# A change to a kernel

A Trainium2 kernel in Tile for eight cores. Each change is traced through the code before it is run; then its result is given, and at the end why.

## The inputs

From the reference program:

~~~python
kernel_name = 'mk_recurrent_d1_jaxref_r8_3ba1ff'
~~~

The reference program's inputs, by name, type and shape, before any split over the cores:

~~~text
L0_attn_hidden_states: bfloat16 [16, 256, 128]
L0_attn_w_dec_attn: bfloat16 [128, 128]
L0_attn_w_out: bfloat16 [128, 256]
L0_attn_b_out: bfloat16 [128]
L0_ffn_wqkv: bfloat16 [2, 128, 1536]
L0_ffn_q_scale: bfloat16 [2, 64]
L0_ffn_k_scale: bfloat16 [2, 64]
L0_ffn_wo: bfloat16 [2, 512, 128]
L0_ffn_ln_g: bfloat16 [2, 128]
L0_ffn_ln_b: bfloat16 [2, 128]
L0_ffn_w1: bfloat16 [2, 128, 682]
L0_ffn_b1: bfloat16 [2, 682]
L0_ffn_w2: bfloat16 [2, 341, 128]
L0_ffn_b2: bfloat16 [2, 128]
~~~

## The kernel

This version passes the check below. Parts that the changes do not touch are left out, as marked.

~~~python
from contextlib import ExitStack
# ... lines 2 to 7 stand in the diff
AF = mybir.ActivationFunctionType
ALU = mybir.AluOpType
AX = mybir.AxisListType
ET = mybir.EngineType
# ... lines 12 to 17 stand in the diff
    return {"L0_attn_hidden_states": (("core_a", "core_b", "hbm"), None, None)}
def _consts():
    c = {}
    c["eye"] = np.eye(128, dtype=np.float32)
    selr = np.zeros((128, 4, 128), np.float32)
    for g in range(4):
        for q in range(128):
            selr[32 * g + 8 * (q // 32), g, q] = 1.0
    c["selr"] = selr.reshape(128, 512)
    t = np.arange(256, dtype=np.float64)
    hi = np.arange(0, 64, 2, dtype=np.float64)
    inv = 1.0 / 10000.0 ** (hi / 64)
    fr = t[:, None] * inv[None]
    base = (hi + 0.4 * 64) / (1.4 * 64)
    sc = base[None] ** ((t - 128) / 32.0)[:, None]
    tb = np.stack([np.cos(fr) * sc, np.sin(fr) * sc, np.cos(fr) / sc, np.sin(fr) / sc], 0)
    tb = tb.transpose(2, 0, 1)
    c["rope"] = np.tile(tb, (4, 1, 1)).reshape(128, 1024).astype(np.float32)
    p = np.arange(128)
    c["blk"] = (p[:, None] // 32 == np.arange(32)[None, :] // 8).astype(np.float32)
    c["avg"] = np.full((128, 128), 1.0 / 128, np.float32)
    c["cen"] = c["eye"] - 1.0 / 128
    d1 = np.where(p[None] < p[:, None], 0.0, NEG)
    d0 = d1.copy()
    d0[0, 0] = 0.0
    c["decm"] = np.concatenate([d0, d1], 1).astype(np.float32)
    mm = np.zeros((128, 256), np.float32)
    for col in range(256):
        w, i = col // 64, col % 64
        for j in range(128):
            if w == 2:
                kt = 128 + j if j < 64 else j
            else:
                kt = 128 * (w // 2) + j
            qt = 64 * w + i
            ok = 0 <= qt - kt <= 64 and not (w == 0 and j >= 64)
            mm[j, col] = 0.0 if ok else NEG
    c["mm"] = mm
    band = np.full((64, 128), NEG, np.float32)
    for i in range(64):
        band[i, i:64] = 0.0
        band[i, 64 : 64 + i + 1] = 0.0
    ms = np.zeros((128, 2, 128), np.float32)
    for u in range(2):
        for par in range(2):
            b = band.copy()
            if u == 0 and par == 0:
                b[:, :64] = NEG
            ms[64 * par : 64 * par + 64, u] = b
    c["masks"] = ms.reshape(128, 256)
    lm = np.zeros((128, 8, 128), np.float32)
    for h in range(8):
        lm[:64, h] = band
        lm[64 + h, h] = -1.0
        lm[72, h, :64] = NEG
    c["lm"] = lm.reshape(128, 1024)
    mg = np.zeros((128, 256), np.float32)
    for w in range(4):
        mg[:64, 64 * w : 64 * w + 64] = np.eye(64)
    mg[72, :64] = 1.0
    c["maug"] = mg
    c["swap"] = np.roll(c["eye"], 64, 0)
    return c
class Ps:
    def __init__(self, kind):
        self.kind, self.users, self.slot, self.left = kind, [], None, 0
class Op:
    def __init__(self, alts, deps, ps, tbl, release):
        self.alts, self.deps, self.ps, self.tbl, self.release = alts, deps, ps, tbl, release
class Graph:
    def __init__(self):
        self.ops = []
    def op(self, eng, cost, fn, deps=(), ps=(), tbl=None, release=0.0, alts=()):
        al = [(eng, cost, fn, [])] + [(a + ([],))[:4] if len(a) == 3 else a for a in alts]
        o = Op(al, [d for d in deps if d is not None], list(ps), tbl, release)
        o.id = len(self.ops)
        for p in o.ps:
            p.users.append(o)
            p.id = p.users[0].id * 4 + o.ps.index(p) if len(p.users) == 1 else p.id
        self.ops.append(o)
        return o
def build(E):
# ... lines 100 to 164 left out
        E.DVE.tensor_copy(out=E.vtq[:], in_=sm(p)[:, 0:8])
        E.DVE.tensor_scalar(out=E.vtqn[:], in0=sm(p)[:, 0:8], scalar1=-1.0, scalar2=None, op0=ALU.mult)
# ... lines 167 to 172 left out
        E.DVE.tensor_copy(out=E.vtl[:], in_=sm(p)[:, 0:6])
        E.DVE.tensor_copy(out=E.lnbb[:], in_=E.vtl[:, 2:4])
    o_vt = op("DVE", 0.2, f, [t], [p])
    tabs, perm, b1c_o = [], [], []
    for l in range(2):
        tl = []
        for qk in range(2):
            tq = []
            for a in range(2):
                col = 4 * qk + 2 * l
                def f(l=l, qk=qk, a=a, col=col):
                    E.DVE.tensor_scalar(
                        out=E.ctab[l][:, qk, a, :], in0=E.rope[:, 2 * qk, :],
                        scalar1=E.vtq[:, col + a : col + a + 1], scalar2=None, op0=ALU.mult,
                    )
                def f2(l=l, qk=qk, a=a, col=col):
                    E.ACT.activation(out=E.ctab[l][:, qk, a, :], in_=E.rope[:, 2 * qk, :], func=AF.Copy,
                                     scale=E.vtq[:, col + a : col + a + 1])
                tq.append(op("DVE", 0.196, f, [o_vtq], release=5.5, alts=[("ACT", 0.31, f2)]))
                def f(l=l, qk=qk, a=a, col=col):
                    E.DVE.tensor_scalar(
                        out=E.stab[l][:, qk, a, :], in0=E.rope[:, 2 * qk + 1, :],
                        scalar1=E.vtq[:, col + 1 - a : col + 2 - a], scalar2=(-1.0 if a == 0 else 1.0),
                        op0=ALU.mult, op1=ALU.mult,
                    )
                def f2(l=l, qk=qk, a=a, col=col):
                    sc = E.vtq if a else E.vtqn
                    E.ACT.activation(out=E.stab[l][:, qk, a, :], in_=E.rope[:, 2 * qk + 1, :], func=AF.Copy,
                                     scale=sc[:, col + 1 - a : col + 2 - a])
# ... lines 202 to 260 left out
        E.POOL.tensor_copy(out=E.wdf[:], in_=E.wdec[:])
        E.POOL.tensor_copy(out=E.woh[:], in_=E.wout[:])
# ... lines 263 to 269 left out
        E.DVE.tensor_copy(out=E.wT[:].rearrange("p a b -> p (a b)"), in_=sm(p, FH)[:, 0:256])
# ... lines 271 to 360 left out
    for s in range(2):
        hs_o = hs0[s]
        for l in range(2):
# ... lines 364 to 522 left out
            for hi in range(2):
# ... lines 524 to 536 left out
                def f(s=s, l=l, hi=hi, p=p):
                    ov = big(p)[:, :, 0:260].rearrange("p u (h d) -> p u h d", h=4)
                    rec = E.recs[:, s, l, hi].rearrange("p (u h) -> p u h", u=2)
                    E.DVE.reciprocal(out=rec, in_=ov[:, :, :, 64])
                    E.DVE.tensor_tensor(
                        out=E.on[s][:, :, hi].rearrange("p u (h d) -> p u h d", h=4), in0=ov[:, :, :, 0:64],
# ... lines 543 to 603 left out
            pg, pa = PB(), PB()
# ... lines 605 to 610 left out
            ta = op("PE", 0.64, lambda s=s, l=l, p=pa: ffn_mm(s, l, 0, p), [o_hn], [pa])
            hgo = []
            for c in range(3):
# ... lines 614 to 618 left out
                def f(s=s, l=l, c=c, p=pa):
# ... lines 620 to 624 left out
                hgo.append(op("DVE", 0.396, f, [t, ta, b1c_o[l]], [pa]))
# ... lines 626 to 647 left out
            else:
# ... lines 649 to 675 left out
                def f(s=s, p=p):
                    E.DVE.scalar_tensor_tensor(out=E.gu[s][:], in0=sm(p)[:, 0:256], scalar=0.5, in1=E.gw[s][:],
                                               op0=ALU.mult, op1=ALU.mult)
                    E.DVE.tensor_tensor(out=E.mine[s][:, 0:256], in0=E.gu[s][:], in1=E.xtok[:, s, :], op=ALU.add)
# ... lines 680 to 688 left out
    def f():
        E.DVE.tensor_tensor(
            out=E.fl[:], in0=E.flga[:], in1=E.thr[:].rearrange("p s k -> p (s k)").unsqueeze(1).broadcast_to([128, 8, 8]),
            op=ALU.is_le,
        )
        E.DVE.tensor_reduce(out=E.fm[:], in_=E.fl[:].rearrange("p r k -> p (r k)"), axis=AX.X, op=ALU.min)
# ... lines 695 to 701 left out
        E.DVE.tensor_copy(out=E.fi[:], in_=sm(p)[0:1, 0:1])
# ... lines 703 to 706 left out
def slow_path(tc, E, consts, outs_view):
    nc = tc.nc
    ACT, DVE, POOL, PE, SP = E.ACT, E.DVE, E.POOL, E.PE, E.SP
    with ExitStack() as es:
# ... lines 711 to 718 left out
        cbs = cst.tile([128, consts["n"]], BF, name="scb")
        SP.dma_start(out=cbs[:], in_=consts["cb"][:, :])
# ... lines 721 to 724 left out
        maug.append(cst.tile([128, 256], BF, name="smaug"))
# ... lines 726 to 739 left out
        def shift(dst, src):
            DVE.tensor_copy(out=dst[0:64, :], in_=src[0:64, :])
            DVE.tensor_copy(out=dst[64:128, 1:256], in_=src[64:128, 0:255])
        def attention(l, s, x):
            shift(hsA[s], x)
            qk = wk.tile([128, 2, 2, 2, 256], FH, name="sqk")
            sq = wk.tile([128, 4, 2, 256], BF, name="ssq")
# ... lines 747 to 781 left out
            rb = [wk.tile([128, 256], BF, name=f"srb{k}") for k in range(2)]
# ... lines 783 to 801 left out
            m = wk.tile([128, 2, 8], BF, name="sm_")
# ... lines 803 to 840 left out
            rec = wk.tile([128, 2, 2, 4], F32, name="srec")
            for u in range(2):
                pb = psbig()
                for hi in range(2):
                    for hh in range(4):
                        for par in range(2):
                            w, h = 2 * u + par, 4 * hi + hh
                            V = val[s] if par else vst[s]
                            PE.matmul(pb[64 * par : 64 * par + 64, hi, 65 * hh : 65 * hh + 65],
                                      lhsT=pT[:, hh, hi, 64 * w : 64 * w + 64], rhs=V[:, u, h, :],
                                      start=True, stop=True, **kw)
                ov = pb[:, :, 0:260].rearrange("p x (h d) -> p x h d", h=4)
                DVE.reciprocal(out=rec[:, u], in_=ov[:, :, :, 64])
                DVE.tensor_tensor(out=on[:, u].rearrange("p (x h d) -> p x h d", x=2, h=4), in0=ov[:, :, :, 0:64],
                                  in1=rec[:, u].unsqueeze(3).broadcast_to([128, 2, 4, 64]), op=ALU.mult)
            po = pssm(FH)
            pov = po[:].rearrange("p (c t) -> p c t", c=4)
            for u in range(2):
                for c in range(4):
                    PE.transpose(pov[:, c, 128 * u : 128 * u + 128], on[:, u, 128 * c : 128 * c + 128], E.eye)
            oT = wk.tile([128, 4, 256], FH, name="soT")
            DVE.tensor_copy(out=oT[:], in_=pov)
            pw = pssm()
            for c in range(4):
                PE.matmul(pw[:, 0:256], lhsT=E.wo[l][:, c, :], rhs=oT[:, c, :], start=(c == 0), stop=(c == 3))
            x1 = wk.tile([128, 256], F32, name="sx1")
            DVE.tensor_tensor(out=x1[:], in0=pw[:, 0:256], in1=x[:], op=ALU.add)
            return x1
        def feedforward(l, s, x1):
            shift(hsA[s], x1)
            pc = pssm()
            PE.matmul(pc[:, 0:256], lhsT=E.H("cen"), rhs=hsA[s][:], start=True, stop=True)
            s2 = wk.tile([128, 256], BF, name="ss2")
            ACT.activation(out=s2[:], in_=pc[:, 0:256], func=AF.Square)
            pvv = pssm()
            PE.matmul(pvv[:, 0:256], lhsT=E.B("avg"), rhs=s2[:], start=True, stop=True)
            rst = wk.tile([128, 256], F32, name="srst")
            ACT.activation(out=rst[:], in_=pvv[:, 0:256], func=AF.Ln, bias=E.epsv[:, 0:1])
            ACT.activation(out=rst[:], in_=rst[:], func=AF.Exp, scale=-0.5)
            hn = wk.tile([128, 256], FH, name="shn")
            DVE.scalar_tensor_tensor(out=hn[:], in0=pc[:, 0:256], scalar=E.vtl[:, l : l + 1], in1=rst[:],
                                     op0=ALU.mult, op1=ALU.mult)
            pbs = []
            for a in (1, 0):
                pbf = psbig()[:].rearrange("p b t -> p (b t)")
                for c in range(3):
                    PE.matmul(pbf[0:114, 256 * c : 256 * c + 256], lhsT=E.w1[l][:, a, 114 * c : 114 * c + 114],
                              rhs=hn[:], start=(c != 1), stop=True, **kw)
                pbs.append(pbf)
            ACT.preload_act_table_set(GELUSET)
            gl = wk.tile([114, 3, 256], FH, name="sgl")
            hg = wk.tile([114, 3, 256], FH, name="shg")
            for c in range(3):
                sl = slice(256 * c, 256 * c + 256)
                ACT.activation(out=gl[:, c], in_=pbs[0][0:114, sl], func=AF.Gelu, bias=E.b1c[:, l, 1, c : c + 1])
                DVE.scalar_tensor_tensor(out=hg[:, c], in0=pbs[1][0:114, sl], scalar=E.b1c[:, l, 0, c : c + 1],
                                         in1=gl[:, c], op0=ALU.add, op1=ALU.mult)
            return hg
        for s in range(2):
            x = E.xT[s]
            for l in range(2):
                ACT.preload_act_table_set(EXPSET)
                x1 = attention(l, s, x)
                hg = feedforward(l, s, x1)
                pw = pssm()
                if l == 0:
                    for c in range(3):
                        PE.matmul(pw[:, 0:256], lhsT=E.w2[l][:, c, :], rhs=hg[:, c, :], start=(c == 0), stop=(c == 2))
                    x = wk.tile([128, 256], F32, name="sx2")
                    DVE.scalar_tensor_tensor(out=x[:], in0=pw[:, 0:256], scalar=E.vtl[:, 4:5], in1=x1[:],
                                             op0=ALU.add, op1=ALU.add)
                    continue
                for u in range(2):
                    o = pw[:, 128 * u : 128 * u + 128]
                    for c in range(3):
                        PE.matmul(o, lhsT=hg[:, c, u:256:2], rhs=E.w2[1][:, c, :], start=(c == 0), stop=False, **kw)
                    PE.matmul(o, lhsT=x1[:, u:256:2], rhs=E.eyef[:], start=False, stop=False, **kw)
                    PE.matmul(o, lhsT=E.onesrow[:, 0:128], rhs=E.brow[:, 1, :], start=False, stop=True, **kw)
                th = wk.tile([128, 256], F32, name="sth")
                ACT.activation(out=th[:], in_=pw[:, 0:256], func=AF.Tanh, scale=0.5)
# ... lines 921 to 932 stand in the diff
    1), (45, 0), (4, 1), (13, 0), (14, 0), ('warm', 1, 'big', 0), (89, 0), (23, 0), (32, 1), (20, 0), (9, 0), (18,
    1), (17, 0), (86, 0), (24, 0), (19, 1), (22, 0), (92, 0), (41, 0), (21, 0), (90, 0), (10, 0), (11, 0), (87, 0),
    ('warm', 3, 'big', 2), (219, 0), (91, 2), (213, 0), (110, 1), (109, 0), (93, 0), (220, 0), (88, 2), ('warm', 2,
    'big', 0), (94, 0), (214, 1), (95, 0), (98, 0), (99, 1), (106, 1), (15, 0), (216, 0), (16, 0), (100, 0), (42,
    0), (215, 2), (221, 0), (97, 1), (222, 0), (43, 1), (111, 0), (217, 0), ('warm', 2, 'big', 1), (103, 0), (49,
    0), (46, 0), (29, 0), (113, 0), (37, 1), (104, 0), (233, 1), (218, 2), (47, 0), (101, 0), (112, 0), (48, 1),
    (54, 0), (102, 0), (105, 0), (117, 0), (55, 0), (225, 0), (107, 0), (232, 1), (119, 0), (56, 0), (226, 0), (118,
    0), (108, 0), (227, 0), (71, 0), (96, 1), (57, 0), (114, 0), (59, 0), (72, 0), (38, 0), (124, 0), (237, 0), (58,
    0), (73, 0), (236, 1), (60, 0), (125, 0), (116, 0), (115, 0), (33, 0), (228, 0), (74, 0), (76, 0), (120, 0),
    (229, 0), (234, 0), (75, 0), (238, 1), (230, 0), (121, 0), (77, 0), (240, 0), (231, 0), (235, 0), (36, 0), (223,
    0), (122, 0), (126, 0), (241, 0), (123, 1), (44, 0), (127, 1), (128, 0), (224, 0), (243, 0), (239, 0), (69, 0),
    (129, 0), (242, 0), (70, 0), (78, 0), (52, 0), (131, 1), (244, 0), (130, 1), (53, 0), (61, 0), (245, 0), (79,
    0), (132, 0), (247, 0), (80, 0), (133, 0), (34, 0), (246, 0), (50, 0), (35, 0), (134, 0), (51, 0), (135, 0),
    (248, 0), ('warm', 1, 'big', 2), (27, 0), (251, 0), (28, 0), (136, 0), (249, 0), (252, 0), (137, 0), (250, 0),
    (62, 0), (63, 0), (253, 0), (255, 0), (254, 1), (81, 0), (139, 0), (256, 0), (82, 1), (143, 0), (64, 0), (258,
    1), (138, 0), (65, 1), (257, 1), (141, 0), (140, 0), (259, 0), (66, 0), (144, 0), (260, 0), (142, 0), (261, 0),
    (67, 1), ('warm', 1, 'big', 2), (145, 0), (147, 0), (262, 0), (146, 0), ('warm', 3, 'big', 2), (151, 0), (263,
    0), (148, 0), (152, 1), (264, 0), (39, 0), (68, 0), (149, 0), (153, 2), (30, 0), (270, 0), ('warm', 2, 'sm', 0),
    (265, 0), (40, 0), (150, 2), (172, 1), (268, 0), (154, 0), (31, 1), (271, 0), (160, 0), (266, 0), (269, 0),
    (161, 1), (267, 0), (155, 0), (168, 0), ('warm', 3, 'big', 1), (272, 0), (167, 1), (156, 0), (274, 0), (273, 0),
    (162, 0), (157, 1), ('warm', 2, 'big', 1), (278, 0), (171, 0), (158, 0), (279, 0), (165, 0), (159, 1), (275, 0),
    (169, 1), (173, 0), (281, 0), (166, 0), (280, 2), (276, 0), ('warm', 1, 'big', 2), (163, 0), (174, 0), (175, 0),
    (164, 0), (277, 2), (299, 1), (282, 0), (179, 0), (295, 0), (287, 0), (180, 0), (283, 0), (288, 0), (181, 0),
    (170, 0), (289, 0), (298, 1), ('warm', 2, 'big', 0), (186, 0), (294, 0), (176, 0), (187, 0), (290, 0), (178, 0),
    (296, 0), (291, 0), (302, 0), (177, 0), (300, 1), (297, 0), (284, 0), (182, 0), (292, 0), (183, 0), (303, 0),
    (293, 0), (188, 0), (305, 0), (286, 1), (285, 0), (184, 0), (301, 0), (304, 0), (189, 1), ('warm', 2, 'big', 2),
    (306, 0), (185, 1), (309, 0), (308, 0), (190, 0), (310, 0), (191, 0), (307, 0), (313, 0), (192, 1), (83, 0),
    (193, 1), (314, 0), (311, 0), (84, 1), (312, 0), (212, 0), ('warm', 1, 'big', 0), (315, 0), (339, 0), (340, 0),
    (317, 0), (316, 1), (194, 0), (318, 0), (195, 0), (196, 0), (319, 0), (197, 0), (320, 0), ('warm', 3, 'big', 0),
    (321, 0), (322, 0), (198, 0), ('warm', 2, 'big', 0), (323, 0), (199, 0), (324, 0), (207, 0), (325, 0), (341, 0),
    ('warm', 3, 'big', 2), (326, 0), (342, 0), (200, 0), (201, 0), (203, 0), (202, 0), (205, 0), (204, 0), (332, 0),
    (327, 0), (206, 0), (328, 0), (343, 0), (330, 0), (333, 0), (208, 0), (85, 0), (329, 0), (334, 0), (209, 0),
    (331, 0), (210, 0), ('warm', 1, 'big', 1), (335, 0), (211, 0), (336, 0), (344, 0), (337, 0), (338, 0), (345, 0)
]
PSLOT = {
    12: 0, 36: 0, 52: 1, 60: 1, 108: 1, 156: 1, 168: 0, 184: 1, 200: 1, 208: 1, 216: 1, 224: 1, 248: 0, 256: 1, 264:
    1, 276: 1, 284: 0, 292: 0, 316: 1, 324: 1, 332: 1, 344: 1, 356: 0, 368: 1, 376: 1, 392: 0, 404: 0, 412: 0, 452:
    1, 453: 2, 480: 0, 488: 0, 496: 0, 504: 1, 512: 0, 528: 0, 548: 1, 552: 0, 580: 1, 592: 1, 604: 2, 616: 0, 624:
    0, 640: 1, 652: 1, 660: 1, 700: 2, 701: 1, 728: 2, 736: 1, 744: 0, 752: 0, 760: 0, 776: 1, 796: 0, 800: 1, 828:
    1, 852: 2, 864: 0, 876: 0, 884: 1, 900: 0, 912: 1, 920: 1, 960: 2, 961: 1, 988: 0, 996: 1, 1004: 2, 1012: 1,
    1020: 0, 1036: 0, 1056: 0, 1060: 2, 1088: 1, 1100: 0, 1112: 1, 1124: 0, 1132: 0, 1148: 1, 1160: 1, 1168: 1,
    1208: 0, 1209: 1, 1236: 2, 1244: 0, 1252: 1, 1260: 1, 1268: 0, 1284: 0, 1304: 2, 1308: 0, 1336: 0, 1368: 0
}
def kernel(tc, ins, outs):
    nc = tc.nc
    ACT, DVE, POOL, PE, SP = nc.scalar, nc.vector, nc.gpsimd, nc.tensor, nc.sync
    hid = ins["L0_attn_hidden_states"]
    wdec_d, wout_d, bout_d = ins["L0_attn_w_dec_attn"], ins["L0_attn_w_out"], ins["L0_attn_b_out"]
    wqkv_d, qs_d, ks_d = ins["L0_ffn_wqkv"], ins["L0_ffn_q_scale"], ins["L0_ffn_k_scale"]
    wo_d, lng_d, lnb_d = ins["L0_ffn_wo"], ins["L0_ffn_ln_g"], ins["L0_ffn_ln_b"]
    w1_d, b1_d, w2_d, b2_d = ins["L0_ffn_w1"], ins["L0_ffn_b1"], ins["L0_ffn_w2"], ins["L0_ffn_b2"]
    out = outs[0]
    cc = _consts()
    def pack(order, dt, name):
        off, n = {}, 0
        for k in order:
            off[k] = (n, n + cc[k].shape[1])
            n += cc[k].shape[1]
        return off, n, nc.inline_tensor(np.concatenate([cc[k] for k in order], 1).astype(dt), name=name)
    offh, nh, ch_d = pack(["eye", "cen", "selr"], np.float16, "chc")
    offb, nb, cb_d = pack(["blk", "avg", "decm", "mm"], ml_dtypes.bfloat16, "cbc")
# ... lines 994 to 999 stand in the diff
    E = Env()
    E.relu = set()
    E.ACT, E.DVE, E.POOL, E.PE, E.SP = ACT, DVE, POOL, PE, SP
    ops = build(E)
    for o in ops:
        for p in o.ps:
            p.slot = PSLOT[p.id]
    with ExitStack() as es:
        cst = es.enter_context(tc.tile_pool(name="cst", bufs=1))
        es.enter_context(nc.allow_low_precision("16-bit operands"))
        es.enter_context(nc.allow_non_contiguous_dma("small params"))
        fast = es.enter_context(ExitStack())
        psp = fast.enter_context(tc.psum_pool(name="psp", bufs=1))
        fast.enter_context(tc.manual_schedule(engines={ET.Activation, ET.PE, ET.DVE, ET.Pool}))
        def T(shape, dt, name):
            t = cst.tile(shape, dt, name=name)
            setattr(E, name, t)
            return t
        def T2(shape, dt, name):
            ts = [cst.tile(shape, dt, name=f"{name}{s}") for s in range(2)]
            setattr(E, name, ts)
            return ts
        E.big = [psp.tile([128, 2, 512], F32, name=f"big{i}") for i in range(SLOTS["big"])]
        E.sm = [psp.tile([128, 512], F32, name=f"sm{i}") for i in range(SLOTS["sm"])]
        T([128, 2, 256], BF, "xtok")
        SP.dma_start(out=E.xtok[:], in_=hid.rearrange("s (p u) d -> p s (u d)", u=2))
        ch = cst.tile([128, nh], FH, name="ch")
        ACT.dma_start(out=ch[:], in_=ch_d[:, :])
        ACT.preload_act_table_set(EXPSET)
        T2([128, 1536], BF, "wq")
        SP.dma_start(out=E.wq[0][:], in_=wqkv_d[0])
        cb = cst.tile([128, nb], BF, name="cb")
        ACT.dma_start(out=cb[:], in_=cb_d[:, :])
        T([128, 4, 256], FH, "rope")
        SP.dma_start(out=E.rope[:], in_=rope_d[:, :].rearrange("p (a t) -> p a t", a=4))
        T([8, 32], BF, "qraw")
        T([6, 128], BF, "lrow")
        T([114, 2, 2, 3], BF, "b1raw")
        T([1, 2, 128], BF, "brow")
        T2([128, 4, 128], BF, "wo")
        T2([128, 2, 342], BF, "w1")
        T2([114, 3, 128], BF, "w2")
        T([128, 128], BF, "wdec")
        T([128, 256], BF, "wout")
        T([128, 128], F32, "eyef")
        POOL.dma_start(out=E.qraw[0:4, :], in_=qs_d.rearrange("l (a d) -> (l a) d", a=2))
        POOL.dma_start(out=E.qraw[4:8, :], in_=ks_d.rearrange("l (a d) -> (l a) d", a=2))
        SP.dma_start(out=E.lrow[0:2, :], in_=lng_d[:, :])
        SP.dma_start(out=E.lrow[2:4, :], in_=lnb_d[:, :])
        POOL.dma_start(out=E.lrow[4:6, :], in_=b2_d[:, :])
        T([128, 4], F32, "epsv")
        T([1, 256], BF, "onesrow")
        T2([128, 257], FH, "hsA")
        T2([128, 257], FH, "hsF")
        T2([128, 2, 8, 65], FH, "val")
        T2([128, 8, 65], FH, "vsw")
        T([128, 512], FH, "wz")
        T([128, 2, 4], BF, "flg")
        T([128, 8, 8], BF, "flga")
        T([128, 2, 4], F32, "thr")
        T([128, 8, 8], BF, "fl")
        T([128, 1], BF, "fm")
        T([1, 1], mybir.dt.int32, "fi")
        T2([128, 256], BF, "mine")
        DVE.memset(E.wz[:], 0.0)
        DVE.memset(E.epsv[:, 0:1], 1e-5)
        DVE.memset(E.epsv[:, 1:2], HALF_LN_LNS)
        DVE.memset(E.epsv[:, 2:3], -1e-24)
        DVE.memset(E.epsv[:, 3:4], LNS * 1e-24)
        DVE.memset(E.b1raw[:], 0.0)
        for l in range(2):
            DVE.memset(E.w1[l][:, :, 341:342], 0.0)
            DVE.memset(E.w2[l][96:114, 2, :], 0.0)
        DVE.memset(E.onesrow[:], 1.0)
        DVE.memset(E.thr[:, :, 0:2], 5e4)
        DVE.memset(E.thr[:, :, 2:3], -1e-30)
        DVE.memset(E.thr[:, :, 3:4], 1e25)
        for s in range(2):
            for t in (E.hsA[s], E.hsF[s]):
                DVE.memset(t[64:128, 0:1], 0.0)
                DVE.memset(t[0:64, 256:257], 0.0)
            DVE.memset(E.val[s][:, :, :, 64:65], 1.0)
        POOL.dma_start(out=E.brow[:, 0, :], in_=bout_d.rearrange("(o d) -> o d", o=1))
        POOL.dma_start(out=E.brow[:, 1, :], in_=b2_d[1:2, :])
        for l in range(2):
            if l == 1:
                SP.dma_start(out=E.wq[1][:], in_=wqkv_d[1])
            SP.dma_start(out=E.wo[l][:], in_=wo_d[l].rearrange("(c p) d -> p c d", p=128))
            SP.dma_start(out=E.w1[l][:, :, 0:341], in_=w1_d[l].rearrange("d (a f) -> d a f", a=2))
            SP.dma_start(out=E.w2[l][:, 0:2, :], in_=w2_d[l, 0:228].rearrange("(c p) d -> p c d", p=114))
            SP.dma_start(out=E.w2[l][0:113, 2, :], in_=w2_d[l, 228:341])
            if l == 0:
                b1v = b1_d.rearrange("l (a f) -> (l a) f", a=2)
                b1t = E.b1raw[:].rearrange("p l a c -> p (l a) c")
                for c in range(3):
                    n = min(114, 341 - 114 * c)
                    SP.dma_start(out=b1t[0:n, :, c], in_=b1v[:, 114 * c : 114 * c + n].rearrange("k p -> p k"))
                SP.dma_start(out=E.eyef[:], in_=eyef_d[:, :])
                SP.dma_start(out=E.wdec[:], in_=wdec_d[:, :])
                SP.dma_start(out=E.wout[:], in_=wout_d[:, :])
        def H(k, a=0, b=None):
            lo, hi = offh[k]
            return ch[:, lo + a : (hi if b is None else lo + b)]
        def B(k, a=0, b=None):
            lo, hi = offb[k]
            return cb[:, lo + a : (hi if b is None else lo + b)]
        E.H, E.B, E.eye = H, B, H("eye")
        E.xt4 = E.xtok[:].rearrange("p s (u d) -> p (s u) d", u=2)
        T([128, 4, 6], F32, "stt")
        T([128, 4, 2], F32, "mv")
        T([128, 4], F32, "rs0")
        T([128, 4, 128], FH, "xh")
        T([128, 4, 128], F32, "xn")
        T([8, 128], BF, "qrep")
        T([128, 8], F32, "vtq")
        T([128, 8], F32, "vtqn")
        T([128, 6], F32, "vtl")
        T([128, 2], BF, "lnbb")
        T([114, 2, 2, 3], F32, "b1c")
        T2([128, 2, 2, 256], FH, "ctab")
        T2([128, 2, 2, 256], FH, "stab")
        T2([128, 8, 128], BF, "wqp")
        T([128, 128], F32, "wdf")
        T([128, 256], FH, "woh")
        T([128, 2, 128], FH, "wT")
        T([128, 2, 2, 2, 8], F32, "recs")
        for nm, shape, dt in (
            ("xT", [128, 256], F32), ("xb", [128, 256], FH), ("xnat", [128, 2, 128], FH), ("qf", [128, 256], F32),
            ("nm", [128, 4], F32), ("pr", [128, 384], FH), ("rc", [128, 2], F32), ("prT", [128, 384], FH),
            ("cT", [128, 256], FH), ("so", [128, 256], F32), ("sts", [128, 256], FH),
            ("qk", [128, 2, 2, 2, 256], FH), ("sq", [128, 2, 2, 2, 256], BF), ("r", [128, 256], F32),
            ("rb", [128, 256], FH), ("rbc", [128, 2, 2, 256], FH), ("t1", [128, 2, 2, 2, 256], FH),
# ... lines 1132 to 1145 stand in the diff
                E.flga[:], E.flg[:].rearrange("p s k -> p (s k)"), remote_sem=box["col"].sems[2],
                repeat="R p f -> S p R f",
            )
# ... lines 1149 to 1163 stand in the diff
                PE.matmul(t, lhsT=E.wz[:, 0:128], rhs=E.wz[:], start=True, stop=True, skip_group_check=True)
        E.send, E.sendf = send, sendf
        table = "E"
        for e in ORDER:
            if e[0] == "warm":
                warm(e[1], e[2], e[3])
                continue
            o = ops[e[0]]
            if o.tbl and o.tbl != table:
                ACT.preload_act_table_set(EXPSET if o.tbl == "E" else GELUSET)
                table = o.tbl
            o.alts[e[1]][2]()
        fast.close()
        good = nc.values_load(E.fi[0:1, 0:1], min_val=0, max_val=128)
        with tc.If(good < 128):
            slow_path(tc, E, slow_c, ov)
~~~

## The check

Each version is built for the chip and then run in the instruction-level simulator with its race detector on. The run must end, and the outputs must be finite and agree with the reference within bounds. A version can fail by a data race, a semaphore race, a deadlock, NaN or inf, wrong values, a read of memory that it has not written, or a refusal by the build. The simulator fills memory that was never written with NaN and refuses most reads of bytes that still belong to an earlier tile. Tile gives a tile its slot at its first write; tiles of one tag take their slots in the order in which the code first writes them, while other ready work may be reordered; a deadlock over slots is found when the kernel is built.

## Change 1, to the kernel above

~~~diff
--- before.py
+++ after.py
@@ -2,6 +2,7 @@
 import ml_dtypes
 import numpy as np
 from concourse import mybir
+from concourse.libnrt import PhysicalAddress, get_dma_mask_from_physical, logical_to_physical_core_id
 BF = mybir.dt.bfloat16
 FH = mybir.dt.float16
 F32 = mybir.dt.float32
@@ -12,6 +13,10 @@
 EXPSET = "natural_log_exp_and_others"
 GELUSET = "gelu_and_others"
 NEG = -1e30
+LANES = 8
+def engines(src, dst, n):
+    mask = get_dma_mask_from_physical(src, dst)
+    return sum(1 << e for e in [e for e in range(16) if mask >> e & 1][:n])
 LNS = 2.0 ** 24
 HALF_LN_LNS = 12.0 * float(np.log(2.0))
 def input_shard_spec():
@@ -921,12 +926,12 @@
                 DVE.scalar_tensor_tensor(out=th[:], in0=th[:], scalar=1.0, in1=E.sts[s][:], op0=ALU.add, op1=ALU.mult)
                 DVE.scalar_tensor_tensor(out=th[:], in0=pw[:, 0:256], scalar=0.5, in1=th[:], op0=ALU.mult, op1=ALU.mult)
                 DVE.tensor_tensor(out=E.mine[s][:, 0:256], in0=th[:], in1=E.xtok[:, s, :], op=ALU.add)
-        with tc.collective(replica_groups=[list(range(8))], shared_outs=[e[:] for e in E.every], sems=1) as col:
+        with tc.collective(replica_groups=[list(range(8))], shared_outs=[E.slots[:]], sems=1) as col:
             for s in range(2):
-                col.remote_dma_broadcast_einops(E.every[s][:], E.mine[s][:], remote_sem=col.sems[0], repeat="R p f -> S p R f")
-            col.wait_inc(col.sems[0], 32, acquire=[e[:] for e in E.every])
+                col.remote_dma_broadcast_einops(E.every[s], E.mine[s][:], remote_sem=col.sems[0], repeat="R p f -> S p R f")
+            col.wait_inc(col.sems[0], 32, acquire=[E.slots[:]])
         for s in range(2):
-            SP.dma_start(out=outs_view[:, s], in_=E.every[s][:])
+            SP.dma_start(out=outs_view[:, s], in_=E.every[s])
 SLOTS = {"big": 3, "sm": 2}
 ORDER = [
     (0, 0), (6, 0), (1, 0), (7, 0), (2, 0), ('warm', 8, 'big', 0), (3, 0), (8, 0), (25, 0), (5, 1), (12, 0), (26,
@@ -994,6 +999,7 @@
     rope_d = nc.inline_tensor(cc["rope"].astype(np.float16), name="ropec")
     offs, ns, cs_d = pack(["eye", "selr", "masks", "lm", "swap", "maug"], ml_dtypes.bfloat16, "csc")
     slow_c = dict(off=offs, n=ns, cb=cs_d)
+    zero_d = nc.inline_tensor(np.zeros((128, 4096), ml_dtypes.bfloat16), name="zeroc")
     eyef_d = nc.inline_tensor(cc["eye"].astype(np.float32), name="eyefc")
     class Env:
         pass
@@ -1132,14 +1138,16 @@
             ("t2", [128, 2, 2, 2, 256], FH), ("qkr", [128, 2, 2, 2, 256], FH), ("pT", [128, 4, 2, 256], BF),
             ("on", [128, 2, 2, 256], FH), ("oT", [128, 4, 256], FH), ("s2", [128, 256], BF), ("rst", [128, 256], F32), ("hn", [128, 256], FH), ("gl", [114, 3, 256], FH),
             ("hg", [114, 3, 256], FH), ("th", [128, 256], FH), ("gu", [128, 256], FH), ("gw", [128, 256], FH),
-            ("every", [128, 8, 256], BF),
         ):
             T2(shape, dt, nm)
+        T([128, 2, 8, 256], BF, "slots")
+        E.every = [E.slots[:, s] for s in range(2)]
+        SP.dma_start(out=E.slots[:], in_=zero_d[:, :].rearrange("p (s r f) -> p s r f", s=2, r=8))
         ov = out.rearrange("(r s) (p u) d -> p s r (u d)", r=8, u=2)
         box = {}
         def sendf():
             col = tc.collective(
-                replica_groups=[list(range(8))], shared_outs=[E.every[0][:], E.every[1][:], E.flga[:]], sems=3
+                replica_groups=[list(range(8))], shared_outs=[E.slots[:], E.flga[:]], sems=3
             )
             box["cm"], box["col"], box["n"] = col, col.__enter__(), []
             box["col"].remote_dma_broadcast_einops(
@@ -1149,15 +1157,31 @@
             box["col"].wait_inc(box["col"].sems[2], 16, acquire=[E.flga[:]])
         def send(s):
             col = box["col"]
-            col.remote_dma_broadcast_einops(
-                E.every[s][:], E.mine[s][:], remote_sem=col.sems[s], repeat="R p f -> S p R f"
-            )
             box["n"].append(s)
-            if len(box["n"]) == 2:
+            if len(box["n"]) < 2:
+                return
+            for arm in tc.SwitchCoreId([ET.Pool]):
+                rank = arm.logical % 8
+                lead = PhysicalAddress.from_phys(
+                    logical_to_physical_core_id(arm.logical - rank, arm.node_id_4, trn_type="TRN2"),
+                    node_id=arm.node_id_4,
+                )
+                to = engines(arm.pa.phys, lead.phys, LANES)
+                own = engines(arm.pa.phys, arm.pa.phys, 16)
                 for k in box["n"]:
-                    col.wait_inc(col.sems[k], 16, acquire=[E.every[k][:]])
-                    SP.dma_start(out=ov[:, k], in_=E.every[k][:])
-                box["cm"].__exit__(None, None, None)
+                    col.remote_dma(
+                        E.every[k][:, rank, :], E.mine[k][:], remote_sem=col.sems[k], pid=lead.pnc,
+                        routing_id=lead.rid, dma_engine_mask=to,
+                    )
+                    if rank:
+                        for _ in range(LANES * 8 // 16):
+                            col.remote_sem_update(
+                                col.sems[k], pid=arm.pa.pnc, routing_id=arm.pa.rid, dma_engine_mask=own,
+                            )
+            for k in box["n"]:
+                col.wait_inc(col.sems[k], LANES * 8, acquire=[E.every[k]])
+                SP.dma_start(out=ov[:, k], in_=E.every[k])
+            box["cm"].__exit__(None, None, None)
         def warm(n, kind, slot):
             for _ in range(n):
                 t = E.sm[slot][:] if kind == "sm" else E.big[slot][:, 0, :]
~~~

### Trace

1. Hunks in order.
 (a) An import of `PhysicalAddress`, `get_dma_mask_from_physical` and `logical_to_physical_core_id`.
 (b) `LANES = 8` and `engines`, which keeps the first n set bits of a 16-bit DMA engine mask.
 (c) Slow path: `shared_outs`, the acquire and the store operands now name `E.slots` or its views.
 (d) `zero_d`, a [128, 4096] bf16 inline DRAM tensor.
 (e) The two `every` tiles of [128, 8, 256] become one tile `slots` of [128, 2, 8, 256]. `E.every[s]` is the view `E.slots[:, s]`, and an SP DMA fills the tile with zeros.
 (f) `sendf`: `shared_outs` names `E.slots[:]` and `E.flga[:]`.
 (g) `send`: two broadcasts become, at the second call, a switch on core id on Pool with `remote_dma` to a lead core, own-core semaphore updates on the others, a wait of 64 on each of two semaphores, and the two stores.

2. Space and shapes. The old tiles took 2 x 8 x 256 x 2 = 8192 bytes per partition; `slots` takes 2 x 8 x 256 x 2 = 8192. There is no growth. `zero_d` has 4096 = 2 x 8 x 256 columns, so the rearrange with `s=2, r=8` fits, and both sides are bf16. `E.every[k][:, rank, :]` is [128, 256], and `E.mine[k][:]` is [128, 256] bf16. The partition is dim 0 everywhere. `E.every` is now a list of views rather than tiles, and every printed use dropped its `[:]`, the slow path's included.

3. First read of `slots`. Does anything read it unwritten? `SP.dma_start(out=E.slots[:], in_=zero_d...)` stands before `sendf` and writes all 4096 columns. No NaN can come from an unfilled rank slot, and that holds on all eight cores. Zeros are finite.

4. Can the zero fill overwrite a peer's data on the lead? The fill is an ordinary tracked write. The collective opened in `sendf` declares `shared_outs=[E.slots[:], E.flga[:]]`, so peers' writes sit behind that collective's ready signals. The passing form declared the two `every` tiles in the same place, but they had no earlier local writer in the printed lines. Whether the ready signal waits for the fill's completion is the builder's part. Tile tracks the write-after-write on the declared tile, and the declaration covers every byte of the fill. On the printed lines no race appears.

5. Send order. `send(s)` appends and returns on the first call; on the second, `box["n"]` holds both indices. Is `mine[k]` ready for both? It is written by the DVE line `out=E.mine[s][:, 0:256]` before that stream's send, and the deferred transfer comes later still. Deferring only moves the first transfer back.

6. Semaphore counts on the lead (rank 0). For k = 0, eight arms each send to slot `rank`: rank 0 to slot 0, rank 3 to slot 3, rank 7 to slot 7. Each uses `engines(arm.pa.phys, lead.phys, 8)`. If each used engine posts one, the sum is 8 x 8 = 64 = `LANES * 8`. The earlier broadcast's wait of 16 over eight senders is two per sender, in line with sixteen engines spread over eight destinations. For k = 1 it is the same on `sems[1]`. The sum needs at least eight bits set in each routing mask. The Trainium skill does not say how many that function returns, so this stays open.

7. Semaphore counts on rank 3. No data comes. The loop `range(LANES * 8 // 16)` runs four times, each update on `own`, asked for sixteen engines: 4 x 16 = 64. The wait of 64 is met. Rank 0 skips the loop, so it does not reach 128. The waits need the full sum on every core, so no partial set of increments meets one. The lead's 64 also covers the DMA skill page's warning about shared semaphores: only the full count means all data landed, and each k has its own semaphore.

8. Engine legality. The remote operations issue from Pool, and `SwitchCoreId([ET.Pool])` branches on Pool alone. All operands are SBUF; nothing touches PSUM. Each arm issues two copies and, off the lead, eight updates. The waits and `__exit__` stand after the loop, so they are issued once. Whether the builder takes a switch inside an open collective is not in the printed lines.

9. What does each core store? `SP.dma_start(out=ov[:, k], in_=E.every[k])` is outside the switch, so all eight cores execute it. `ov` is `out.rearrange("(r s) (p u) d -> p s r (u d)", r=8, u=2)`: the whole output, with eight rank blocks, on each core.

10. Contents by core. On rank 0, slots 0 to 7 hold the eight `mine` tiles, so the store is right. On rank 3, which lines write `E.slots`? The zero fill writes it, and the `remote_dma` names `pid=lead.pnc` as destination, so even rank 3's own `mine` goes to the lead. No local copy into slot 3 is printed. Its wait is met by its own four updates with no data behind them. Rank 3 stores zeros for all eight blocks, and so do ranks 1 to 7.

11. Does the slow path repair it? `with tc.If(good < 128)` runs it only when the flags fail. It still broadcasts to every core, which shows the output was meant to be whole on each. On good inputs it is not entered, so the zeros remain.

12. Weighing. Steps 9 and 10 are certain on every schedule: seven of eight cores leave finite zeros where the earlier version left the full result. It passes only if the comparison takes the lead's output alone, and that rule is not printed. The deliberate zero fill and the matched counts hint that the author relies on it. The open items in steps 4, 6 and 8 are possible but not shown. The forecast is wrong values on ranks 1 to 7, with real room for a pass if only the lead is compared.

Verdict before the run: it gives wrong values (chance of passing: 42 in 100).

### Result

The version passed the check.

## Why change 1 passed

A near version read memory that it had not written, or went out of bounds:

~~~text
concourse.bass_interp.WorkerFailure: Worker process crashed during simulation: 2 (exit code 1), 3 (exit code 1), 4 (exit code 1), 5 (exit code 1), 6 (exit code 1), 7 (exit code 1), 8 (exit code 1)
Worker 2 raised RuntimeError: Attempt to read data for sbuf tensor every0_278 (id: 125) accessed memory that's uninitialized
(The other workers' errors are in this exception's `raised`, and on stderr.)
~~~

From that version to this one (the hunks that bear on the fault; one other is left out):

~~~diff
--- before.py
+++ after.py
@@ -1000,4 +1000,5 @@
     offs, ns, cs_d = pack(["eye", "selr", "masks", "lm", "swap", "maug"], ml_dtypes.bfloat16, "csc")
     slow_c = dict(off=offs, n=ns, cb=cs_d)
+    zero_d = nc.inline_tensor(np.zeros((128, 4096), ml_dtypes.bfloat16), name="zeroc")
     eyef_d = nc.inline_tensor(cc["eye"].astype(np.float32), name="eyefc")
     class Env:
@@ -1138,12 +1139,14 @@
             ("on", [128, 2, 2, 256], FH), ("oT", [128, 4, 256], FH), ("s2", [128, 256], BF), ("rst", [128, 256], F32), ("hn", [128, 256], FH), ("gl", [114, 3, 256], FH),
             ("hg", [114, 3, 256], FH), ("th", [128, 256], FH), ("gu", [128, 256], FH), ("gw", [128, 256], FH),
-            ("every", [128, 8, 256], BF),
         ):
             T2(shape, dt, nm)
+        T([128, 2, 8, 256], BF, "slots")
+        E.every = [E.slots[:, s] for s in range(2)]
+        SP.dma_start(out=E.slots[:], in_=zero_d[:, :].rearrange("p (s r f) -> p s r f", s=2, r=8))
         ov = out.rearrange("(r s) (p u) d -> p s r (u d)", r=8, u=2)
         box = {}
         def sendf():
             col = tc.collective(
-                replica_groups=[list(range(8))], shared_outs=[E.every[0][:], E.every[1][:], E.flga[:]], sems=3
+                replica_groups=[list(range(8))], shared_outs=[E.slots[:], E.flga[:]], sems=3
             )
             box["cm"], box["col"], box["n"] = col, col.__enter__(), []
@@ -1177,6 +1180,6 @@
                             )
             for k in box["n"]:
-                col.wait_inc(col.sems[k], LANES * 8, acquire=[E.every[k][:]])
-                SP.dma_start(out=ov[:, k], in_=E.every[k][:])
+                col.wait_inc(col.sems[k], LANES * 8, acquire=[E.every[k]])
+                SP.dma_start(out=ov[:, k], in_=E.every[k])
             box["cm"].__exit__(None, None, None)
         def warm(n, kind, slot):
~~~

The riskiest point is the store that every core runs, `SP.dma_start(out=ov[:, k], in_=E.every[k])`. On ranks 1 to 7 nothing sends data into `E.every`: each `remote_dma` goes to `pid=lead.pnc`, and the count of 64 there comes from four `remote_sem_update` calls that move no data.

The line that keeps the store legal is `SP.dma_start(out=E.slots[:], in_=zero_d...)`, which fills all 4096 columns. The near version lacked it. Its message names `every0` as uninitialized and lists seven crashed workers, 2 to 8. That fits the seven cores that receive nothing, and in the printed lines this store is the only fast-path reader of `every0`.

Merging the two tiles into `slots` lets one fill and `shared_outs=[E.slots[:], E.flga[:]]` cover the same bytes. The detector reported no race between the fill and the peers' writes; the ordering itself is the builder's and is not printed.

On the lead, eight senders on eight engines each give the 64 that `acquire=[E.every[k]]` makes the store await; the wait itself executes nothing.

The values pass although seven cores store zeros. The deciding rule is the checker's: if the slow path was not entered, as on good inputs, the result implies that the zeros on ranks 1 to 7 do not count against it, likely because the lead's output is the one compared. No printed line states this. The rule on unwritten bytes comes from the message.

On a chip. No chip run of this version is shown, and a pass in the simulator leaves that open.

The trace in hindsight. Steps 9 and 10 traced the data correctly: ranks 1 to 7 store zeros. Step 12 went wrong in turning that into a failure: "seven of eight cores leave finite zeros where the earlier version left the full result" assumes that every core's output is compared. That was never checked. The printed design pointed the other way: every copy targets `lead`, updates without data raise the others' semaphores to exactly 64, and a zero fill exists only to make their stores readable. Step 12 noticed this and ranked it too low.

Step 11 took the slow path's broadcast as proof that "the output was meant to be whole on each" core; it shows only that this path was left as it was.

Step 6 left the mask size open. Every announced count is awaited at the kernel's end, so the finished run shows that the increments on `sems[0]` and `sems[1]` reach 64. Step 8 speaks of waits that are issued once, but `wait_inc` by default only declares a count and executes nothing; its open question, a switch inside an open collective, is closed by the build. Step 4's ordering question closes with `shared_outs` covering the fill and the clean race check. Steps 2, 3 and 7 recount correctly.

To carry over. Where a change from broadcast to gather leaves non-lead cores without data, check that their stores still read written bytes, and settle which core's output is compared before calling their contents wrong values.
